# A change to a kernel

A Trainium2 kernel in raw Bass. Each change is traced through the code before it is run; then its result is given, and at the end why.

## The inputs

From the reference program:

~~~python
kernel_name = 'mk_flamingo_gated_d1_seqx_r4_92af99'
~~~

The reference program's inputs, by name, type and shape:

~~~text
x: float32 [4, 512, 512]
ctx_2048: float32 [4, 512, 512]
g_xattn: float32 [1]
g_ffn: float32 [1]
L0_xattn_Wq: float32 [512, 512]
L0_xattn_bq: float32 [512]
L0_xattn_Wk: float32 [512, 512]
L0_xattn_bk: float32 [512]
L0_xattn_Wv: float32 [512, 512]
L0_xattn_bv: float32 [512]
L0_xattn_Wo: float32 [512, 512]
L0_xattn_bo: float32 [512]
L0_ffn_weight: float32 [512, 512]
L0_ffn_scale_weight: float32 [512]
L0_ffn_bias: float32 [512]
~~~

## The kernel

This version passes the check below. Parts that the changes do not touch are left out, as marked.

~~~python
from contextlib import ExitStack
import concourse.bass as bass
from concourse import mybir
F32 = mybir.dt.float32
F32R = mybir.dt.float32r
ALU = mybir.AluOpType
ACT = mybir.ActivationFunctionType
AXIS_X = mybir.AxisListType.X
P = 128
B, S, D = 4, 512, 512
H, HD = 16, 32
KC = D // P
QH = P // HD
TILES = 2
TOK = TILES * P
CHUNKS = B * S // TOK
PER_B = S // TOK
OCT = 8
OCTS = P // OCT
PAIRS = OCT // 2
HT = H * TILES
BANK = 512
GROUPS = QH
# ... lines 24 to 35 stand in the diff
def gated_attention_kernel(nc, x, ctx_t, g_attn, g_ffn, wq_t, bq, wk_t, bk, wv_t, bv, wo_t, bo,
                           wf_t, scale, bf, v_scratch, out):
    stack = ExitStack()
    with stack:
        def sb(name, shape, dt=F32):
            return stack.enter_context(nc.sbuf_tensor(name, shape, dt))
        def psum(name, banks=1):
            return stack.enter_context(nc.psum_tensor(name, [P, banks * BANK], F32))
        def sem(name):
            return stack.enter_context(nc.semaphore(name))
        weights = {n: sb(f"{n}_parts", [P, 2, KC, D], F32R) for n in ("wv", "wq", "wk", "wo", "wf")}
        ident = sb("ident", [P, P])
        same_token = sb("same_token", [P, OCT])
        bq_col, bk_col = sb("bq_col", [P, KC]), sb("bk_col", [P, KC])
        bv_row, bo_row, bf_row = sb("bv_row", [P, D]), sb("bo_row", [P, D]), sb("bf_row", [P, D])
        scale_row = sb("scale_row", [P, D])
        gates = sb("gates", [P, 2])
        tanh_g = sb("tanh_g", [P, 2])
        minus_half = sb("minus_half", [P, TILES])
        x_norm = sb("x_norm", [P, TILES, D])
        x_res = sb("x_res", [P, TILES, D])
        stats = [sb(f"stats{i}", [P, TILES, 6]) for i in (1, 2)]
        moments = [sb(f"moments{i}", [P, TILES, 2]) for i in (1, 2)]
        var_eps = [sb(f"var_eps{i}", [P, TILES]) for i in (1, 2)]
        rstd = [sb(f"rstd{i}", [P, TILES]) for i in (1, 2)]
        ctx_raw = sb("ctx_raw", [P, KC, TOK])
        ctx_parts = sb("ctx_parts", [P, 2, KC, TOK], F32R)
        xa_parts = sb("xa_parts", [P, 2, KC, TOK], F32R)
        x2_parts = sb("x2_parts", [P, 2, KC, TOK], F32R)
        q_t, k_t = sb("q_t", [P, GROUPS, KC, GT]), sb("k_t", [P, GROUPS, KC, GT])
        v_or_norm = sb("v_or_norm", [P, TILES, D])
        v_rows = x2_norm = v_or_norm
        q_pad = sb("q_pad", [P, GROUPS, QH, KC, GT])
        k_rows = sb("k_rows", [P, QH, KC, GT])
        k_keys = sb("k_keys", [P, GT, H])
        v_keys = sb("v_keys", [P, TILES * OCTS, HD])
        turned = sb("turned", [P, OCTS, 2, 2, H])
        peak = sb("peak", [P, OCTS, 2])
        probs = sb("probs", [P, OCTS, 2, H])
        total = sb("total", [P, OCTS, 2])
        inv_total = sb("inv_total", [P, OCTS, 2])
# ... lines 77 to 82 stand in the diff
        w_raw = [w.rearrange("p (k n) -> p k n", k=KC) for w in (
            spread_flat[:, 0], spread_flat[:, 1], late[:].rearrange("p a n -> p (a n)"))]
        acc = [psum(f"acc{i}") for i in range(2)]
        turn_ps = [psum(f"turn_ps{i}") for i in range(2)]
        score_ps = [psum(f"score_ps{i}") for i in range(2)]
        attn_ps = psum("attn_ps", 2)
        last_tile = ((acc[1], slice(0, D // 2)), (attn_ps, slice(D // 2, D)))
        biases_in, bv_in, consts_in = sem("biases_in"), sem("bv_in"), sem("consts_in")
        x_in, res_in, ctx_in = sem("x_in"), sem("res_in"), sem("ctx_in")
        q_moved, k_moved, k_laid = sem("q_moved"), sem("k_moved"), sem("k_laid")
        q_saved = sem("q_saved")
# ... lines 94 to 99 stand in the diff
        ctx0_lo = sem("ctx0_lo")
        w_scaled, w_hi, w_lo = sem("w_scaled"), sem("w_hi"), sem("w_lo")
        v_mm, q_mm, k_mm, o_mm, f_mm = (sem(n) for n in ("v_mm", "q_mm", "k_mm", "o_mm", "f_mm"))
        score_mm, attn_mm, x1_turned, x2_turned = (
            sem(n) for n in ("score_mm", "attn_mm", "x1_turned", "x2_turned"))
        v_out, q_out, k_out, o_out, f_out, a_out = (
            sem(n) for n in ("v_out", "q_out", "k_out", "o_out", "f_out", "a_out"))
        x1_hi, x1_lo, x2_hi, x2_lo, ctx_hi, ctx_lo, at_hi, at_lo = (
# ... lines 108 to 114 stand in the diff
        n_rstd = [sem(f"n{i}_rstd") for i in (1, 2)]
        n_done = [sem(f"n{i}_done") for i in (1, 2)]
        res_biased, x2_biased = sem("res_biased"), sem("x2_biased")
        q_scratch = nc.dram_tensor("q_scratch", (P, KC * TOK), F32, kind="Internal").ap()
        k_scratch = nc.dram_tensor("k_scratch", (P, KC * TOK), F32, kind="Internal").ap()
        x_rows = x.rearrange("b s d -> (b s) d")
        out_rows = out.rearrange("b s d -> (b s) d")
        def tiles_of(rows, c):
            return rows[bass.ds(c * TOK, TOK), :].rearrange("(t p) n -> p t n", p=P)
        def by_rows(w):
            return w.rearrange("(k p) n -> p k n", p=P)
        W_ORDER = [("wk", wk_t, 0, (0, P, D // 2)), ("wq", wq_t, 1, (0, D // 2)), ("wv", wv_t, 2, (0, D // 2)),
                   ("wo", wo_t, 0, (0, D // 2)), ("wf", wf_t, 2, (0, D // 2))]
        WK, WQ, WV, WO, WF = range(len(W_ORDER))
# ... lines 129 to 134 stand in the diff
        block = stack.enter_context(nc.Block())
        def steps(engine, step, ahead=2):
            step(0)
            step(1)
            with engine.Fori(2, CHUNKS - ahead) as i:
                step(i)
            for i in range(CHUNKS - ahead, CHUNKS + 1):
                step(i)
        def exists(c):
            return not isinstance(c, int) or 0 <= c < CHUNKS
        def first(c):
# ... lines 146 to 155 stand in the diff
                reached(sp, x1_turned, TILES * c)
                sp.sem_inc(sp_passed, 1)
                sp.dma_start(x_norm[:], tiles_of(x_rows, c)).then_inc(x_in, DMA)
            def load_res(c):
                reached(sp, o_out, TILES * c)
                sp.sem_inc(sp_passed, 1)
                sp.dma_start(x_res[:], tiles_of(x_rows, c)).then_inc(res_in, DMA)
            def load_ctx(c):
                reached(sp, ctx_lo, c)
                if isinstance(c, int) and c == 1:
                    sp.wait_ge(ctx0_lo, 1)
                sp.sem_inc(sp_passed, 1)
                sp.dma_start(ctx_raw[:], ctx_t[:, bass.ds(c * TOK, TOK)].rearrange(
                    "(k p) n -> p k n", p=P)).then_inc(ctx_in, DMA)
            def save_q(c):
                sp.wait_ge(q_out, KC * (c + 1))
                reached(sp, q_moved, DMA * GROUPS * c)
# ... lines 173 to 182 left out
            def save_k(c):
                sp.wait_ge(k_out, KC * (c + 1))
                reached(sp, k_moved, DMA * GROUPS * c)
                sp.sem_inc(sp_passed, 1)
                sp.dma_start(k_scratch[:], k_t[:].rearrange("p t m n -> p (t m n)")).then_inc(k_saved, DMA)
            def load_k(c):
                sp.wait_ge(k_saved, DMA * (c + 1))
                sp.sem_inc(sp_passed, 1)
                reached(sp, k_laid, c)
                for t in range(GROUPS):
                    sp.dma_start(k_rows[HD * t:HD * (t + 1)].rearrange("p q m n -> p q (m n)"),
                                 k_scratch[:].rearrange("(q d) (t x) -> t d q x", q=QH, t=GROUPS)[t]
# ... lines 195 to 198 left out
                sp.dma_start(tiles_of(v_scratch, c), v_rows[:]).then_inc(v_saved, DMA)
            def load_v(c):
                sp.wait_ge(v_saved, DMA * (c + 1))
                reached(sp, attn_mm, 2 * c)
# ... lines 203 to 216 stand in the diff
                    if W_ORDER[m][2] == slot:
                        sp.wait_ge(w_lo, pieces_to(m, len(W_ORDER[m][3]) - 1))
                sp.dma_start(piece(w_raw[slot], n, j), piece(by_rows(w), n, j)).then_inc(w_in[n, j], DMA)
            load_ctx(0)
# ... lines 221 to 240 left out
            load_w(WF, 0)
            load_w(WF, 1)
            sp.dma_start(scale_row[:], scale.partition_broadcast(P)).then_inc(consts_in, DMA)
            for n_gate, dram in enumerate((g_attn, g_ffn)):
                sp.dma_start(gates[:, n_gate:n_gate + 1], dram.partition_broadcast(P)).then_inc(consts_in, DMA)
            for row, dram in ((bo_row, bo), (bf_row, bf)):
                sp.dma_start(row[:], dram.partition_broadcast(P)).then_inc(consts_in, DMA)
            load_v(0)
# ... lines 249 to 257 stand in the diff
                    save_k(i + 1)
                    load_k(i + 1)
                    save_q(i + 1)
                    load_q(i + 1)
                if exists(i + 1):
                    save_v(i + 1)
                if exists(i - 1) and not late_f(i - 1):
                    save_y(i - 1)
                if exists(i + 1):
                    load_v(i + 1)
                if exists(i + 3):
                    load_x(i + 3)
# ... lines 270 to 276 stand in the diff
                if user in ("v", "o", "f"):
                    pe.wait_ge({"v": v_out, "o": o_out, "f": f_out}[user], TILES * c + b + 1)
                elif user:
                    pe.wait_ge({"q": q_out, "k": k_out}[user], KC * c + 2 * (b + 1))
            def product(dst, left, right, low_ready=None):
                terms = [(k, a, b) for a, b in ((HI, HI), (HI, LO), (LO, HI)) for k in range(KC)]
                for n, (k, a, b) in enumerate(terms):
                    if low_ready and (k, a) == (0, LO):
# ... lines 285 to 295 stand in the diff
            def cols_layer(w, parts, done, prev, prev_c, w_new=None, between=None):
                for b in range(2):
                    bank_free(prev, prev_c, b)
                    for m in (2 * b, 2 * b + 1):
                        if between and m == 2:
                            between()
                        if w_new is not None and P * m in W_ORDER[w_new][3]:
                            pe.wait_ge(w_lo, pieces_to(w_new, W_ORDER[w_new][3].index(P * m)))
                        last = product(acc[b][:, TOK * (m % 2):TOK * (m % 2 + 1)],
                                       lambda a, k: weights[w][:, a, k, P * m:P * (m + 1)],
                                       lambda c, k: parts[:, c, k, :])
                    last.then_inc(done, 1)
            def turn(src, done, t):
                for k in range(KC):
                    last = pe.transpose(turn_ps[t][:, P * k:P * (k + 1)], src[:, t, P * k:P * (k + 1)], ident[:])
                last.then_inc(done, 1)
            def turn_x1(c, prev):
# ... lines 313 to 316 left out
            def turn_x2(c, prev, tiles=range(TILES)):
                for t in tiles:
                    pe.wait_ge(n_done[1], TILES * c + t + 1)
                    prev(t)
                    turn(x2_norm, x2_turned, t)
            def x1_read(c):
                return lambda t: pe.wait_ge(x1_lo, TILES * c + t + 1)
            def x2_read(c):
                return lambda t: pe.wait_ge(x2_lo, TILES * c + t + 1)
            def v_layer(c):
                rows_layer(ctx_parts, "wv", v_mm, lambda t: bank_free("q", c, t))
            def q_layer(c, w_new=None):
                pe.wait_ge(x1_lo, TILES * (c + 1))
                cols_layer("wq", xa_parts, q_mm, "k", c, w_new)
            def k_layer(c, prev, prev_c, w_new=None, between=None):
                pe.wait_ge(ctx_lo, c + 1)
                cols_layer("wk", ctx_parts, k_mm, prev, prev_c, w_new, between)
            def o_layer(c, prev, prev_c):
                def high_ready(t):
# ... lines 336 to 350 stand in the diff
                for b in range(2):
                    reached(pe, s_turned, 2 * c if isinstance(c, int) and c == 0 else 2 * c - 1 + b)
                    for o in range(ROUNDS_A_BANK):
                        for pair in range(PAIRS):
                            n = PAIRS * (ROUNDS_A_BANK * b + o) + pair
                            last = pe.matmul(
                                score_ps[b][HD * pair:HD * (pair + 1), P * o:P * (o + 1)],
                                k_keys[:, 2 * n:2 * n + 2].rearrange("p s g -> p (s g)"),
                                q_pad[:].rearrange("p t q m (n s) -> p (t q m) n s", s=2)[:, :, n],
                                start=True, stop=True)
                    last.then_inc(score_mm, 1)
            def attend(c):
# ... lines 363 to 369 stand in the diff
                            last = pe.matmul(
                                attn_ps[HD * t:HD * (t + 1), P * eight:P * (eight + 1)],
                                v_keys[:, GT // OCT * t + eight, :],
                                spread[:, GROUPS // TILES * eight + t // TILES, H * (t % TILES):H * (t % TILES + 1), :],
                                start=True, stop=True)
                    last.then_inc(attn_mm, 1)
            def keep_clock(count):
                for _ in range(count):
                    pe.matmul(score_ps[0][:, :P], ident[:], ident[:], start=True, stop=True)
            pe.wait_ge(consts_made, 1)
            keep_clock(WARM[0])
            pe.wait_ge(ctx0_lo, 1)
            k_layer(0, None, 0, w_new=WK, between=lambda: turn_x1(0, lambda t: None))
            q_layer(0, w_new=WQ)
            pe.wait_ge(w_lo, pieces_to(WV, 1))
            v_layer(0)
# ... lines 386 to 439 stand in the diff
                high(ctx_parts[:, HI], ctx_raw[:]).then_inc(ctx_hi, 1)
# ... lines 441 to 446 stand in the diff
                    if m % 2 == 0:
                        act.wait_ge(ready, 2 * c + m // 2 + 1)
                    nc.scalar.activation(
                        dst[:, :, m, :],
                        acc[m // 2][:, TOK * (m % 2):TOK * (m % 2 + 1)].rearrange("p (t n) -> p t n", t=GROUPS),
                        ACT.Identity, bias=bias[:, m:m + 1]).then_inc(done, 1)
# ... lines 453 to 456 left out
            def lay_keys(c):
                act.wait_ge(k_moved, DMA * GROUPS * (c + 1))
                reached(act, score_mm, 2 * c)
                nc.scalar.activation(k_keys[:].rearrange("p n (m q) -> p n m q", q=QH),
                                     k_rows[:].rearrange("p q m n -> p n m q"), ACT.Identity).then_inc(k_laid, 1)
            def attn_copy(c, tile):
                if tile == 0:
                    act.wait_ge(attn_mm, 2 * (c + 1))
                    reached(act, at_lo, TILES * c)
# ... lines 466 to 481 stand in the diff
                name, _, slot, _ = W_ORDER[n]
                if n == WF:
                    act.wait_ge(w_scaled, j + 1)
# ... lines 485 to 496 left out
            w_high(WO, 0)
            w_high(WO, 1)
            ctx_high(1)
# ... lines 500 to 507 stand in the diff
                    k_bias(i + 1)
                if first(i):
                    act.wait_ge(consts_in, 5 * DMA)
                    nc.scalar.activation(tanh_g[:], gates[:], ACT.Tanh).then_inc(gates_done, 1)
                if exists(i + 1):
                    q_bias(i + 1)
                if first(i):
                    w_high(WF, 0)
                    w_high(WF, 1)
                if exists(i):
                    attn_copy(i, 0)
# ... lines 519 to 529 stand in the diff
            steps(act, scalar_step)
        @block.vector
        def _(dve):
            def low(dst, src, hi):
                return nc.vector.tensor_tensor(dst, src, hi.bitcast(F32), ALU.subtract)
            def turned_lo(parts, hi_done, done, c, tiles=range(TILES)):
                for t in tiles:
                    dve.wait_ge(hi_done, TILES * c + t + 1)
                    n = slice(P * t, P * (t + 1))
                    low(parts[:, LO, :, n], turn_ps[t][:].rearrange("p (k n) -> p k n", k=KC),
                        parts[:, HI, :, n]).then_inc(done, 1)
            def row_stats(which, src, c, t):
                if which == 0 and t == 0:
                    dve.wait_ge(x_in, DMA * (c + 1))
                if which == 1:
                    dve.wait_ge(o_out, TILES * c + t + 1)
                nc.vector.bn_stats(stats[which][:, t, :], src[:, t, :]).then_inc(n_stats[which], 1)
            def variance(which, c, tiles):
                done = TILES * c + tiles[-1] + 1
                dve.wait_ge(n_stats[which], done)
                dve.sem_inc(dve_passed, 1)
                for t in tiles:
                    nc.vector.bn_aggr(moments[which][:, t, :], stats[which][:, t, :]).then_inc(n_aggr[which], 1)
                dve.wait_ge(n_aggr[which], done)
                t = slice(tiles[0], tiles[-1] + 1)
                nc.vector.tensor_scalar(var_eps[which][:, t], moments[which][:, t, 1], EPS, None,
                                        ALU.add).then_inc(n_eps[which], len(tiles))
            def norm_stats(which, src, c, tiles=(0, 1)):
                for t in tiles:
                    row_stats(which, src, c, t)
                variance(which, c, tiles)
            def norm_apply(which, src, dst, c, tiles=(0, 1)):
                dve.wait_ge(n_rstd[which], TILES * c + tiles[-1] + 1)
                for t in tiles:
                    nc.vector.tensor_scalar(dst[:, t, :], src[:, t, :], moments[which][:, t, 0:1],
# ... lines 565 to 575 stand in the diff
                nc.vector.tensor_tensor(raw, raw, scale_row[:, D // 2 * j:D // 2 * (j + 1)].unsqueeze(1)
                                        .broadcast_to([P, KC, D // 2]), ALU.mult).then_inc(w_scaled, 1)
            def w_low(n, j):
                name, _, slot, _ = W_ORDER[n]
                dve.wait_ge(w_hi, pieces_to(n, j))
                low(piece(weights[name][:, LO], n, j), piece(w_raw[slot], n, j),
                    piece(weights[name][:, HI], n, j)).then_inc(w_lo, 1)
            def v_bias(c, t):
                dve.wait_ge(v_mm, TILES * c + t + 1)
                if exists(c - 2):
                    dve.wait_ge(x2_turned, TILES * (c - 1))
                else:
                    reached(dve, v_saved, DMA * c)
                nc.vector.tensor_tensor(v_rows[:, t, :], acc[t][:], bv_row[:], ALU.add).then_inc(v_out, 1)
            def scores_turn(c):
                flat = turned[:].rearrange("p o a b g -> p (o a b g)")
                for b in range(2):
                    dve.wait_ge(score_mm, 2 * c + b + 1)
                    nc.vector.transpose(
                        flat[:, BANK * b:BANK * (b + 1)].rearrange("p (e s x) -> p e s x", s=2, x=HT),
                        score_ps[b][:].rearrange("p (e x s) -> p e s x", x=HT, s=2)).then_inc(s_turned, 1)
            def own(token):
                return turned[:, :, token, token, :]
            def softmax_a(c):
                dve.wait_ge(s_turned, 2 * (c + 1))
                for s in range(2):
                    nc.vector.tensor_reduce(peak[:, :, s], own(s), AXIS_X, ALU.max).then_inc(s_peak, 1)
                for s in range(2):
                    dve.wait_ge(s_peak, 2 * c + s + 1)
                    last = nc.vector.tensor_tensor(probs[:, :, s, :], own(s),
                                                   peak[:, :, s].unsqueeze(2).broadcast_to([P, OCTS, H]),
                                                   ALU.subtract)
                last.then_inc(s_sub, 1)
            def softmax_b(c):
                dve.wait_ge(s_exp, c + 1)
                nc.vector.tensor_reduce(total[:], probs[:], AXIS_X, ALU.add).then_inc(s_total, 1)
# ... lines 612 to 614 left out
                nc.vector.tensor_tensor(probs[:], probs[:], inv_total[:].unsqueeze(3).broadcast_to([P, OCTS, 2, H]),
                                        ALU.mult).then_inc(s_probs, 1)
                dve.wait_ge(s_probs, c + 1)
                nc.vector.transpose(probs_t[:].rearrange("p o c -> p (o c)"),
                                    probs[:].rearrange("p o s g -> p (o s g)")).then_inc(s_back, 1)
# ... lines 620 to 626 stand in the diff
                    same_token[:].unsqueeze(1).broadcast_to([P, n * HT, OCT]), ALU.mult).then_inc(spread_dve, 1)
            def attn_low(c, t):
# ... lines 629 to 646 stand in the diff
            w_low(WK, 0)
            w_low(WK, 1)
            norm_stats(0, x_norm, 0)
            norm_apply(0, x_norm, x_norm, 0)
# ... lines 651 to 656 left out
            norm_stats(0, x_norm, 1)
            norm_apply(0, x_norm, x_norm, 1)
# ... lines 659 to 664 left out
            def vector_step(i):
# ... lines 666 to 683 left out
                if first(i):
# ... lines 685 to 688 left out
                    for row, n in ((bo_row, 0), (bf_row, 1)):
                        nc.vector.tensor_scalar(row[:], row[:], tanh_g[:, n:n + 1], None,
                                                ALU.mult).then_inc(rows_scaled, 1)
                if exists(i - 1):
                    for t in range(TILES):
                        second_stats(i - 1, t)
                        second_apply(i - 1, t)
                if exists(i + 2):
                    norm_stats(0, x_norm, i + 2)
                    if first(i):
                        w_low(WF, 0)
                        w_low(WF, 1)
                    norm_apply(0, x_norm, x_norm, i + 2)
                if exists(i - 1):
                    turned_lo(x2_parts, x2_hi, x2_lo, i - 1)
                v_bias(i + 1, 0)
                v_bias(i + 1, 1)
                if not late_f(i - 1):
                    attn_low(i, 0)
                    attn_low(i, 1)
                    if exists(i - 1):
                        f_residual(i - 1, 0)
                        f_residual(i - 1, 1)
            def last_softmax_step(i):
                attn_low(i - 1, 0)
# ... lines 714 to 740 stand in the diff
            steps(dve, vector_step)
        @block.gpsimd
        def _(pool):
            def root(which, c, first=0, count=TILES):
                t = slice(first, first + count)
                pool.wait_ge(n_eps[which], TILES * c + first + count)
                nc.gpsimd.tensor_tensor(rstd[which][:, t], var_eps[which][:, t], minus_half[:, t],
                                        ALU.pow).then_inc(n_rstd[which], count)
            def ctx_low(c, first_k=0):
                pool.wait_ge(ctx_hi, c + 1)
                k = slice(first_k, KC)
                nc.gpsimd.tensor_tensor(ctx_parts[:, LO, k], ctx_raw[:, k], ctx_parts[:, HI, k].bitcast(F32),
                                        ALU.subtract).then_inc(ctx_lo, 1)
            def res_bias(c):
                pool.wait_ge(res_in, DMA * (c + 1))
                for t in range(TILES):
                    nc.gpsimd.tensor_tensor(x_res[:, t, :], x_res[:, t, :], bo_row[:], ALU.add
                                            ).then_inc(res_biased, 1)
# ... lines 759 to 775 stand in the diff
            nc.gpsimd.memset(same_token[:], 1.0).then_inc(made, 1)
            nc.gpsimd.memset(minus_half[:], -0.5).then_inc(made, 1)
            pool.wait_ge(made, 3)
            nc.gpsimd.affine_select(out=ident[:], in_=ident[:], compare_op=ALU.not_equal, fill=1.0, base=0,
                                    pattern=[[-1, P]], channel_multiplier=1).then_inc(consts_made, 1)
            nc.gpsimd.affine_select(out=same_token[:], in_=same_token[:], compare_op=ALU.is_ge, fill=0.0, base=0,
                                    pattern=[[-H, OCT]], channel_multiplier=1).then_inc(made, 1)
            pool.wait_ge(made, 4)
            nc.gpsimd.affine_select(out=same_token[:], in_=same_token[:], compare_op=ALU.is_ge, fill=0.0,
                                    base=H - 1, pattern=[[H, OCT]], channel_multiplier=-1).then_inc(consts_made, 1)
            ctx_low(0, KC // 2)
            root(0, 0)
            nc.gpsimd.memset(q_pad[:], 0.0).then_inc(zeroed, 1)
            root(0, 1)
            ctx_low(1)
# ... lines 791 to 797 stand in the diff
                    root(1, i - 1, 1, 1)
                if exists(i + 2):
                    root(0, i + 2)
                if exists(i - 1):
                    x2_bias(i - 1)
                if exists(i):
                    if first(i):
# ... lines 805 to 809 left out
def kernel(**inputs):
# ... lines 811 to 815 left out
    def cols(v):
# ... lines 817 to 837 left out
~~~

## The check

Each version is built for the chip and then run in the instruction-level simulator with its race detector on. The run must end, and the outputs must be finite and agree with the reference within bounds. A version can fail by a data race, a semaphore race, a deadlock, NaN or inf, wrong values, a read of memory that it has not written, or a refusal by the build. The simulator fills memory that was never written with NaN and refuses most reads of bytes that still belong to an earlier tile.

## Change 1, to the kernel above

~~~diff
--- before.py
+++ after.py
@@ -24,12 +24,12 @@
 GT = TOK // GROUPS
 ROUNDS_A_BANK = BANK // (2 * GROUPS * H)
 POOL_OCTS = 6
-LAST_POOL_OCTS = 8
+ACT_TOKENS = OCT // 2
 EPS = 1e-5
 HI, LO = 0, 1
 DMA = 16
 MOVES = GROUPS * QH
-WARM = (12, 6, 0, 2, 4, 3)
+WARM = (12, 6)
 def reached(engine, semaphore, value):
     if not (isinstance(value, int) and value <= 0):
         engine.wait_ge(semaphore, value)
@@ -77,6 +77,7 @@
         probs_t = sb("probs_t", [P, OCTS, HT])
         spread = sb("spread", [P, OCTS, HT, OCT])
         late = sb("late", [P, 2, TOK * KC])
+        x2_spare = sb("x2_spare", [P, TILES, D])
         attn_t = late[:, 0].rearrange("p (k n) -> p k n", k=KC)
         x2 = late[:, 1].rearrange("p (t n) -> p t n", t=TILES)
         spread_flat = spread[:].rearrange("p o h t -> p (o h t)").rearrange("p (s w) -> p s w", s=2)
@@ -94,6 +95,7 @@
         k_saved = sem("k_saved")
         v_saved, v_in = sem("v_saved"), sem("v_in")
         y_saved = [sem(f"y_saved{t}") for t in range(TILES)]
+        y_spare_saved = sem("y_spare_saved")
         sp_passed, dve_passed = sem("sp_passed"), sem("dve_passed")
         zeroed, consts_made, gates_done, rows_scaled = (
             sem("zeroed"), sem("consts_made"), sem("gates_done"), sem("rows_scaled"))
@@ -108,7 +110,8 @@
             sem(n) for n in ("x1_hi", "x1_lo", "x2_hi", "x2_lo", "ctx_hi", "ctx_lo", "at_hi", "at_lo"))
         s_turned, s_peak, s_sub, s_exp, s_total, s_inv, s_probs, s_back = (
             sem(n) for n in ("s_turned", "s_peak", "s_sub", "s_exp", "s_total", "s_inv", "s_probs", "s_back"))
-        spread_dve, spread_pool = sem("spread_dve"), sem("spread_pool")
+        spread_dve, spread_pool, spread_act = sem("spread_dve"), sem("spread_pool"), sem("spread_act")
+        a_out_dve = sem("a_out_dve")
         n_stats = [sem(f"n{i}_stats") for i in (1, 2)]
         n_aggr = [sem(f"n{i}_aggr") for i in (1, 2)]
         n_eps = [sem(f"n{i}_eps") for i in (1, 2)]
@@ -129,6 +132,10 @@
         def piece(w, n, j):
             starts = (*W_ORDER[n][3], D)
             return w[:, :, starts[j]:starts[j + 1]]
+        def attn_rows(t, q):
+            return attn_t[HD * q:HD * (q + 1), :, GT * t:GT * (t + 1)].rearrange("p m (o e) -> p m o e", e=OCT)
+        def attn_block(t, q):
+            return attn_ps[HD * t:HD * (t + 1), :].rearrange("p (o q m e) -> p q m o e", q=QH, m=KC, e=OCT)[:, q]
         def pieces_to(n, j):
             return sum(len(W_ORDER[m][3]) for m in range(n)) + j + 1
         w_in = {(n, j): sem(f"{w[0]}_in{j}") for n, w in enumerate(W_ORDER) for j in range(len(w[3]))}
@@ -146,10 +153,21 @@
             return isinstance(c, int) and c == 0
         def final(c):
             return isinstance(c, int) and c == CHUNKS - 1
-        def pool_octs(c):
-            return LAST_POOL_OCTS if final(c) else POOL_OCTS
         def late_f(c):
             return isinstance(c, int) and c == CHUNKS - 3
+        def x2_of(c):
+            return x2_spare if isinstance(c, int) and c == CHUNKS - 2 else x2
+        def f_banks(c, t):
+            if final(c) and t == TILES - 1:
+                return last_tile
+            if isinstance(c, int) and c >= CHUNKS - 3:
+                return ((score_ps[t], slice(0, D)),)
+            return ((acc[t], slice(0, D)),)
+        def copies(c, tile, engine):
+            if not final(c):
+                return range(QH) if engine == "act" else ()
+            own = 3 if tile == 0 else 2
+            return range(own) if engine == "act" else range(own, QH)
         @block.sync
         def _(sp):
             def load_x(c):
@@ -203,14 +221,13 @@
                 sp.sem_inc(sp_passed, 1)
                 sp.dma_start(v_keys[:], v_scratch[bass.ds(c * TOK, TOK), :].rearrange(
                     "(o t) (g d) -> (t g) o d", t=OCT, d=HD)).then_inc(v_in, DMA)
-            def save_y(c):
-                for t in range(TILES):
-                    for n, (_, cols) in enumerate(
-                            last_tile if final(c) and t == TILES - 1 else ((None, slice(0, D)),)):
+            def save_y(c, tiles=range(TILES)):
+                for t in tiles:
+                    for n, (_, cols) in enumerate(f_banks(c, t)):
                         sp.wait_ge(f_out, TILES * c + t + n + 1)
                         sp.sem_inc(sp_passed, 1)
-                        sp.dma_start(out_rows[bass.ds(c * TOK + P * t, P), cols], x2[:, t, cols]
-                                     ).then_inc(y_saved[t], DMA)
+                        sp.dma_start(out_rows[bass.ds(c * TOK + P * t, P), cols], x2_of(c)[:, t, cols]
+                                     ).then_inc(y_saved[t] if x2_of(c) is x2 else y_spare_saved, DMA)
             def load_w(n, j):
                 _, w, slot, _ = W_ORDER[n]
                 for m in range(n):
@@ -249,9 +266,11 @@
             load_x(2)
             def sync_step(i):
                 if late_f(i - 2):
-                    save_y(i - 2)
+                    save_y(i - 2, (0,))
                 if exists(i):
                     load_res(i)
+                if late_f(i - 2):
+                    save_y(i - 2, (1,))
                 if exists(i + 2):
                     load_ctx(i + 2)
                 if exists(i + 1):
@@ -270,7 +289,8 @@
             steps(sp, sync_step, ahead=3)
             sp.wait_ge(v_saved, DMA * CHUNKS)
             for t in range(TILES):
-                sp.wait_ge(y_saved[t], DMA * (CHUNKS + (len(last_tile) - 1 if t == TILES - 1 else 0)))
+                sp.wait_ge(y_saved[t], DMA * (CHUNKS - 1 + (len(last_tile) - 1 if t == TILES - 1 else 0)))
+            sp.wait_ge(y_spare_saved, DMA * TILES)
         @block.tensor
         def _(pe):
             def bank_free(user, c, b):
@@ -285,11 +305,11 @@
                         low_ready()
                     last = pe.matmul(dst, left(a, k), right(b, k), start=(n == 0), stop=(n == len(terms) - 1))
                 return last
-            def rows_layer(parts, w, done, high_ready, low_ready=None, halves=False):
-                for t in range(TILES):
+            def rows_layer(parts, w, done, high_ready, low_ready=None, banks=lambda t: ((acc[t], slice(0, D)),),
+                           tiles=range(TILES)):
+                for t in tiles:
                     high_ready(t)
-                    for n, (bank, cols) in enumerate(
-                            last_tile if halves and t == TILES - 1 else ((acc[t], slice(0, D)),)):
+                    for n, (bank, cols) in enumerate(banks(t)):
                         product(bank[:, cols], lambda a, k: parts[:, a, k, P * t:P * (t + 1)],
                                 lambda b, k: weights[w][:, b, k, cols],
                                 (lambda: low_ready(t)) if low_ready and n == 0 else None).then_inc(done, 1)
@@ -336,15 +356,26 @@
                     pe.wait_ge(at_hi, TILES * c + t + 1)
                     bank_free(prev, prev_c, t)
                 rows_layer(xa_parts, "wo", o_mm, high_ready, lambda t: pe.wait_ge(at_lo, TILES * c + t + 1))
-            def f_layer(c, prev, prev_c, in_tile_0=None):
+            def f_layer(c, prev, prev_c):
                 def high_ready(t):
                     pe.wait_ge(x2_hi, TILES * c + t + 1)
                     bank_free(prev, prev_c, t)
+                rows_layer(x2_parts, "wf", f_mm, high_ready, lambda t: pe.wait_ge(x2_lo, TILES * c + t + 1))
+            def late_f_tile(c, t, within=None):
+                def high_ready(t):
+                    pe.wait_ge(x2_hi, TILES * c + t + 1)
+                    if late_f(c):
+                        pe.wait_ge(s_turned, TILES * (CHUNKS - 1) + t + 1)
+                    elif final(c) and t == TILES - 1:
+                        pe.wait_ge(o_out, TILES * CHUNKS)
+                        pe.wait_ge(at_hi, TILES * CHUNKS)
+                    else:
+                        pe.wait_ge(f_out, TILES * (c - 1) + t + 1)
                 def low_ready(t):
-                    if in_tile_0 and t == 0:
-                        in_tile_0()
+                    if within:
+                        within()
                     pe.wait_ge(x2_lo, TILES * c + t + 1)
-                rows_layer(x2_parts, "wf", f_mm, high_ready, low_ready, halves=final(c))
+                rows_layer(x2_parts, "wf", f_mm, high_ready, low_ready, lambda t: f_banks(c, t), (t,))
             def score(c):
                 pe.wait_ge(q_moved, DMA * GROUPS * (c + 1))
                 pe.wait_ge(k_laid, c + 1)
@@ -363,7 +394,11 @@
                 pe.wait_ge(v_in, DMA * (c + 1))
                 reached(pe, a_out, MOVES * c)
                 for b, spread_done in enumerate((spread_dve, spread_pool)):
-                    pe.wait_ge(spread_done, c + 1)
+                    if final(c) and b == 0:
+                        pe.wait_ge(spread_dve, c + 1)
+                        pe.wait_ge(spread_act, 1)
+                    elif not final(c):
+                        pe.wait_ge(spread_done, c + 1)
                     for o in range(ROUNDS_A_BANK):
                         for t in range(GROUPS):
                             eight = ROUNDS_A_BANK * b + o
@@ -386,54 +421,60 @@
             turn_x1(1, x1_read(0))
             keep_clock(WARM[1])
             def tensor_step(i):
-                if exists(i):
-                    score(i)
-                if late_f(i - 2):
-                    f_layer(i - 2, "v", i)
+                if final(i - 1):
+                    return last_tensor_step(i)
+                score(i)
+                if final(i):
+                    late_f_tile(i - 2, 0)
+                    o_layer(i - 1, "v", i)
+                    late_f_tile(i - 2, 1)
+                    turn_x2(i - 1, x2_read(i - 2), (0,))
+                    attend(i)
+                    return
                 if exists(i - 1):
                     if not exists(i - 2):
                         pe.wait_ge(w_lo, pieces_to(WO, 1))
                     o_layer(i - 1, *(("f", i - 2) if exists(i - 2) else ("v", i)))
-                if exists(i + 1):
-                    k_layer(i + 1, *(("o", i - 1) if exists(i - 1) else ("v", i)))
-                    q_layer(i + 1)
-                if exists(i):
-                    attend(i)
-                if exists(i + 1):
-                    if exists(i - 1):
-                        turn_x2(i - 1, x1_read(i + 1))
-                    v_layer(i + 1)
-                    if exists(i - 1) and not late_f(i - 1):
-                        if not exists(i - 2):
-                            pe.wait_ge(w_lo, pieces_to(WF, 1))
-                        f_layer(i - 1, "v", i + 1)
-                else:
-                    keep_clock(WARM[2 * (i - CHUNKS) + 4])
-                    turn_x2(i - 1, x2_read(i - 2), (0,))
-                    keep_clock(WARM[2 * (i - CHUNKS) + 5])
-                    f_layer(i - 1, "o", i - 1, lambda: turn_x2(i - 1, x2_read(i - 2), (1,)))
+                k_layer(i + 1, *(("o", i - 1) if exists(i - 1) else ("v", i)))
+                q_layer(i + 1)
+                attend(i)
+                if exists(i - 1):
+                    turn_x2(i - 1, x1_read(i + 1))
+                v_layer(i + 1)
+                if exists(i - 1) and not late_f(i - 1):
+                    if not exists(i - 2):
+                        pe.wait_ge(w_lo, pieces_to(WF, 1))
+                    f_layer(i - 1, "v", i + 1)
                 if exists(i + 2):
                     turn_x1(i + 2, x2_read(i - 1) if exists(i - 1) else x1_read(i + 1))
+            def last_tensor_step(i):
+                late_f_tile(i - 2, 0, lambda: turn_x2(i - 2, x2_read(i - 3), (1,)))
+                o_layer(i - 1, "o", i - 2)
+                late_f_tile(i - 2, 1, lambda: turn_x2(i - 1, x2_read(i - 2), (0,)))
+                late_f_tile(i - 1, 0, lambda: turn_x2(i - 1, x2_read(i - 2), (1,)))
+                late_f_tile(i - 1, 1)
             steps(pe, tensor_step)
         @block.scalar
         def _(act):
             def high(dst, src):
                 return nc.scalar.activation(dst, src, ACT.Identity)
-            def turned_hi(parts, ready, done, c, free):
-                for t in range(TILES):
+            def turned_hi(parts, ready, done, c, free, tiles=range(TILES)):
+                for t in tiles:
                     act.wait_ge(ready, TILES * c + t + 1)
-                    free()
+                    free(t)
                     high(parts[:, HI, :, P * t:P * (t + 1)],
                          turn_ps[t][:].rearrange("p (k n) -> p k n", k=KC)).then_inc(done, 1)
             def x1_high(c):
-                def free():
+                def free(t):
                     if exists(c - 2):
                         act.wait_ge(o_mm, TILES * (c - 1))
                     else:
                         reached(act, q_mm, 2 * c)
                 turned_hi(xa_parts, x1_turned, x1_hi, c, free)
-            def x2_high(c):
-                turned_hi(x2_parts, x2_turned, x2_hi, c, lambda: reached(act, f_mm, TILES * c))
+            def x2_high(c, tiles=range(TILES)):
+                def free(t):
+                    reached(act, f_mm, TILES * (c - 1) + t + 1 if isinstance(c, int) and c > 0 else TILES * c)
+                turned_hi(x2_parts, x2_turned, x2_hi, c, free, tiles)
             def ctx_high(c):
                 act.wait_ge(ctx_in, DMA * (c + 1))
                 reached(act, v_mm, 2 * c)
@@ -441,6 +482,13 @@
             def exp(c):
                 act.wait_ge(s_sub, c + 1)
                 nc.scalar.activation(probs[:], probs[:], ACT.Exp).then_inc(s_exp, 1)
+            def spread_some(c):
+                act.wait_ge(s_back, c + 1)
+                act.wait_ge(attn_mm, 2 * c)
+                for e in range(ACT_TOKENS):
+                    last = nc.scalar.activation(spread[:, :, :, e], probs_t[:], ACT.Identity,
+                                                scale=same_token[:, e:e + 1])
+                last.then_inc(spread_act, 1)
             def cols_bias(c, dst, bias, ready, taken, each, done):
                 reached(act, taken, each * c)
                 for m in range(KC):
@@ -466,16 +514,16 @@
                     if first(c):
                         act.wait_ge(w_lo, pieces_to(WF, 1))
                 for t in range(tile * GROUPS // TILES, (tile + 1) * GROUPS // TILES):
-                    for q in range(QH):
-                        nc.scalar.activation(
-                            attn_t[HD * q:HD * (q + 1), :, GT * t:GT * (t + 1)]
-                            .rearrange("p m (o e) -> p m o e", e=OCT),
-                            attn_ps[HD * t:HD * (t + 1), :].rearrange(
-                                "p (o q m e) -> p q m o e", q=QH, m=KC, e=OCT)[:, q], ACT.Identity).then_inc(a_out, 1)
+                    for q in copies(c, tile, "act"):
+                        nc.scalar.activation(attn_rows(t, q), attn_block(t, q), ACT.Identity).then_inc(a_out, 1)
             def attn_high(c, tile):
                 if tile == 0:
                     act.wait_ge(q_mm, 2 * (c + 2) if exists(c + 1) else 2 * CHUNKS)
-                act.wait_ge(a_out, MOVES * c + MOVES // TILES * (tile + 1))
+                if final(c):
+                    act.wait_ge(a_out, MOVES * c + sum(2 * len(copies(c, t, "act")) for t in range(tile + 1)))
+                    act.wait_ge(a_out_dve, sum(2 * len(copies(c, t, "dve")) for t in range(tile + 1)))
+                else:
+                    act.wait_ge(a_out, MOVES * c + MOVES // TILES * (tile + 1))
                 high(xa_parts[:, HI, :, P * tile:P * (tile + 1)],
                      attn_t[:, :, P * tile:P * (tile + 1)]).then_inc(at_hi, 1)
             def w_high(n, j):
@@ -500,8 +548,19 @@
             x1_high(1)
             lay_keys(0)
             def scalar_step(i):
-                if exists(i):
-                    exp(i)
+                if final(i - 1):
+                    x2_high(i - 1)
+                    return
+                exp(i)
+                if final(i):
+                    spread_some(i)
+                    x2_high(i - 1, (0,))
+                    attn_copy(i, 0)
+                    attn_high(i, 0)
+                    attn_copy(i, 1)
+                    attn_high(i, 1)
+                    x2_high(i - 1, (1,))
+                    return
                 if exists(i + 1):
                     if not first(i):
                         x1_high(i + 1)
@@ -519,11 +578,11 @@
                 if exists(i - 1):
                     x2_high(i - 1)
                 if exists(i):
-                    attn_copy(i, 1)
+                    attn_high(i, 0)
                 if exists(i + 1):
                     lay_keys(i + 1)
                 if exists(i):
-                    attn_high(i, 0)
+                    attn_copy(i, 1)
                     attn_high(i, 1)
                 if exists(i + 2):
                     ctx_high(i + 2)
@@ -565,11 +624,11 @@
                                             rstd[which][:, t:t + 1], ALU.subtract, ALU.mult
                                             ).then_inc(n_done[which], 1)
             def second_stats(c, t):
-                norm_stats(1, x2, c, (t,))
+                norm_stats(1, x2_of(c), c, (t,))
             def second_apply(c, t):
                 if t == 0:
                     dve.wait_ge(v_saved, DMA * (c + 2 if exists(c + 1) else CHUNKS))
-                norm_apply(1, x2, x2_norm, c, (t,))
+                norm_apply(1, x2_of(c), x2_norm, c, (t,))
             def scale_w(j):
                 dve.wait_ge(w_in[WF, j], DMA)
                 raw = piece(w_raw[W_ORDER[WF][2]], WF, j)
@@ -620,7 +679,15 @@
             def spread_first(c):
                 dve.wait_ge(s_back, c + 1)
                 reached(dve, attn_mm, 2 * c)
-                n = OCTS - pool_octs(c)
+                if final(c):
+                    nc.vector.tensor_tensor(
+                        spread[:, :, :, ACT_TOKENS:].rearrange("p o h t -> p (o h) t"),
+                        probs_t[:].rearrange("p o h -> p (o h)").unsqueeze(2).broadcast_to(
+                            [P, OCTS * HT, OCT - ACT_TOKENS]),
+                        same_token[:, ACT_TOKENS:].unsqueeze(1).broadcast_to([P, OCTS * HT, OCT - ACT_TOKENS]),
+                        ALU.mult).then_inc(spread_dve, 1)
+                    return
+                n = OCTS - POOL_OCTS
                 nc.vector.tensor_tensor(
                     spread[:, :n].rearrange("p o h t -> p (o h) t"),
                     probs_t[:, :n].rearrange("p o h -> p (o h)").unsqueeze(2).broadcast_to([P, n * HT, OCT]),
@@ -629,18 +696,25 @@
                 dve.wait_ge(at_hi, TILES * c + t + 1)
                 n = slice(P * t, P * (t + 1))
                 low(xa_parts[:, LO, :, n], attn_t[:, :, n], xa_parts[:, HI, :, n]).then_inc(at_lo, 1)
+            def attn_some(c, tile):
+                if tile == 0:
+                    dve.wait_ge(attn_mm, 2 * (c + 1))
+                    dve.wait_ge(at_lo, TILES * c)
+                for t in range(tile * GROUPS // TILES, (tile + 1) * GROUPS // TILES):
+                    for q in copies(c, tile, "dve"):
+                        nc.vector.tensor_copy(attn_rows(t, q), attn_block(t, q)).then_inc(a_out_dve, 1)
             def f_residual(c, t):
                 dve.wait_ge(x2_biased, TILES * c + t + 1)
-                for n, (bank, cols) in enumerate(
-                        last_tile if final(c) and t == TILES - 1 else ((acc[t], slice(0, D)),)):
+                for n, (bank, cols) in enumerate(f_banks(c, t)):
                     dve.wait_ge(f_mm, TILES * c + t + n + 1)
-                    nc.vector.scalar_tensor_tensor(x2[:, t, cols], bank[:, cols], tanh_g[:, 1:2], x2[:, t, cols],
-                                                   ALU.mult, ALU.add).then_inc(f_out, 1)
+                    nc.vector.scalar_tensor_tensor(x2_of(c)[:, t, cols], bank[:, cols], tanh_g[:, 1:2],
+                                                   x2_of(c)[:, t, cols], ALU.mult, ALU.add).then_inc(f_out, 1)
             def o_residual(c, t):
-                reached(dve, y_saved[t], DMA * c)
+                if x2_of(c) is x2:
+                    reached(dve, y_saved[t], DMA * (c - 1 if final(c) else c))
                 dve.wait_ge(o_mm, TILES * c + t + 1)
                 dve.wait_ge(res_biased, TILES * c + t + 1)
-                nc.vector.scalar_tensor_tensor(x2[:, t, :], acc[t][:], tanh_g[:, 0:1], x_res[:, t, :],
+                nc.vector.scalar_tensor_tensor(x2_of(c)[:, t, :], acc[t][:], tanh_g[:, 0:1], x_res[:, t, :],
                                                ALU.mult, ALU.add).then_inc(o_out, 1)
             dve.wait_ge(ctx_hi, 1)
             low(ctx_parts[:, LO, :KC // 2], ctx_raw[:, :KC // 2], ctx_parts[:, HI, :KC // 2]).then_inc(ctx0_lo, 1)
@@ -714,27 +788,30 @@
                 attn_low(i - 1, 1)
                 f_residual(i - 2, 0)
                 softmax_b(i)
-                f_residual(i - 2, 1)
-                spread_first(i)
                 o_residual(i - 1, 0)
                 second_stats(i - 1, 0)
+                spread_first(i)
+                second_apply(i - 1, 0)
                 o_residual(i - 1, 1)
-                second_apply(i - 1, 0)
                 second_stats(i - 1, 1)
                 turned_lo(x2_parts, x2_hi, x2_lo, i - 1, (0,))
                 second_apply(i - 1, 1)
+                f_residual(i - 2, 1)
+                attn_some(i, 0)
+                attn_some(i, 1)
+                attn_low(i, 0)
+                f_residual(i - 1, 0)
+                attn_low(i, 1)
                 turned_lo(x2_parts, x2_hi, x2_lo, i - 1, (1,))
-                for t in range(TILES):
-                    f_residual(i - 1, t)
-                    attn_low(i, t)
             def last_step(i):
                 o_residual(i - 1, 0)
                 second_stats(i - 1, 0)
                 second_apply(i - 1, 0)
                 o_residual(i - 1, 1)
                 second_stats(i - 1, 1)
+                second_apply(i - 1, 1)
                 turned_lo(x2_parts, x2_hi, x2_lo, i - 1, (0,))
-                second_apply(i - 1, 1)
+                f_residual(i - 2, 1)
                 turned_lo(x2_parts, x2_hi, x2_lo, i - 1, (1,))
                 f_residual(i - 1, 0)
                 f_residual(i - 1, 1)
@@ -759,17 +836,17 @@
             def x2_bias(c):
                 for t in range(TILES):
                     pool.wait_ge(n_done[1], TILES * c + t + 1)
-                    nc.gpsimd.tensor_tensor(x2[:, t, :], x2[:, t, :], bf_row[:], ALU.add
+                    nc.gpsimd.tensor_tensor(x2_of(c)[:, t, :], x2_of(c)[:, t, :], bf_row[:], ALU.add
                                             ).then_inc(x2_biased, 1)
             def spread_last(c):
                 pool.wait_ge(s_back, c + 1)
                 reached(pool, attn_mm, 2 * c)
-                first = OCTS - pool_octs(c)
+                first = OCTS - POOL_OCTS
                 nc.gpsimd.tensor_tensor(
                     spread[:, first:].rearrange("p o h t -> p (o h) t"),
                     probs_t[:, first:].rearrange("p o h -> p (o h)").unsqueeze(2).broadcast_to(
-                        [P, pool_octs(c) * HT, OCT]),
-                    same_token[:].unsqueeze(1).broadcast_to([P, pool_octs(c) * HT, OCT]),
+                        [P, POOL_OCTS * HT, OCT]),
+                    same_token[:].unsqueeze(1).broadcast_to([P, POOL_OCTS * HT, OCT]),
                     ALU.mult).then_inc(spread_pool, 1)
             made = sem("made")
             nc.gpsimd.memset(ident[:], 0.0).then_inc(made, 1)
@@ -791,7 +868,7 @@
             pool.wait_ge(w_lo, pieces_to(WO, 1))
             pool.wait_ge(consts_made, 2)
             def pool_step(i):
-                if exists(i):
+                if exists(i) and not final(i):
                     spread_last(i)
                 if exists(i - 1):
                     root(1, i - 1, 0, 1)
~~~

### Trace

1. Hunks in order. Constants: `LAST_POOL_OCTS` goes, `ACT_TOKENS` = 4 arrives, `WARM` shrinks to two entries. New buffer `x2_spare` [P,2,512]; new semaphores `y_spare_saved`, `spread_act`, `a_out_dve`. Helpers: `attn_rows`, `attn_block`, `x2_of`, `f_banks`, `copies`. SP: `save_y` takes tiles and the spare; `sync_step` splits chunk 5's save around `load_res`; end waits are recounted. PE: `rows_layer` takes banks and tiles, `late_f_tile` is new, `attend` changes its waits for chunk 7, `tensor_step` is rewritten with `last_tensor_step`. ACT: per-tile `x2_high`, `spread_some`, split `attn_copy`, `attn_high` on two counts, loop order changed, new tails. DVE: spare-aware `second_*`, `f_residual`, `o_residual`, last `spread_first`, `attn_some`, reordered tails. Pool: `x2_bias` on the spare, no spread for chunk 7.

2. Space. CHUNKS = 8, GT = 64, HT = 32. In KiB: weights 80, rows 8, x_norm and x_res 8, ctx_raw 4, three part buffers 24, q_t and k_t 8, v_or_norm 4, q_pad 16, k_rows, k_keys, v_keys 12, turned 4, probs and probs_t 4, spread 16, late 8, spare 4, ident 0.5, small ones under 1. The sum is about 201 of roughly 208 usable, so it fits.

3. Which steps are static? PE, ACT and the printed DVE steps use `steps(..., ahead=2)`: 0, 1, Fori 2..5, then 6, 7, 8. SP uses ahead=3. `x2_of`, `f_banks` and `late_f` test `isinstance(c, int)`; chunks 6 and 7 are reached as i-1 with i = 7, 8, and chunk 5 as i-1 at i = 6. All are Python ints. A loop variable falls to `x2` and `acc`, as intended.

4. Does attend(7) have all of `spread`? ACT writes `spread[:, :, :, e]` for e = 0..3 from `probs_t[:]`, both [P,16,32]; DVE writes `ACT_TOKENS:`, 4..7, over all octs. `attend` waits `spread_dve` ≥ 8 and `spread_act` ≥ 1 before both banks' matmuls. The `spread_act` increment rides the last of four ACT instructions, and the Trainium skill calls ScalarE's queue strict FIFO. The WAR against attend(6) is `act.wait_ge(attn_mm, 2 * c)` = 14. The new ACT read of `same_token` follows Pool through `attn_mm`: PE waited `spread_pool`, and Pool waited `consts_made` ≥ 2. The two writers touch disjoint words.

5. PE step 7. `score(7)`, then `late_f_tile(5, 0)` into `score_ps[0]` waits x2_hi 11 and s_turned 15, so the score bank is read out first; tile 1 waits s_turned 16. o_layer(6) waits v_out 15 and 16, at_hi and at_lo 13 and 14; attn_low(6) stands at the head of the DVE tail. `turn_x2(6, tile 0)` waits n_done[1] 13, which needs `second_apply(6, 0)`; that sits behind `spread_first(7)`, which needs only s_back 8 and attn_mm 14. No cycle.

6. PE step 8. late_f_tile(6,0): x2_hi 13 comes from ACT after `spread_some`; f_out 11 from f_residual(5,0). Inside it turn_x2(6,1) needs n_done 14: second_apply(6,1) follows turned_lo(6,0), needing x2_hi 13 only. o_layer(7) needs at_lo 15 and 16 and o_out 13 and 14. late_f_tile(6,1) needs f_out 12 and x2_hi 14; turn_x2(7,0) inside needs n_done 15, from last_step after o_mm 15, already issued. late_f_tile(7,0): x2_hi 15, f_out 13, turn_x2(7,1) with n_done 16 and x2_lo 14. late_f_tile(7,1): o_out 16 and at_hi 16. DVE's f_residual(6,1) needs f_mm 14, whose `within` needs nothing later on DVE. The circle does not close on itself.

7. `x2_parts` reuse. x2_high(6,0) waits f_mm 2·5+0+1 = 11; (6,1) waits 12; chunk 7 waits 13 and 14. PE's f_mm order is 11..15, then 16, 17 for the two halves. DVE's low writes wait x2_hi, thus inherit these. In the loop the wait is 2c, all earlier tiles.

8. `x2_norm` reuse. second_apply(7,0) overwrites rows that turn_x2(6,0) read; DVE passed x2_hi 13 in turned_lo(6,(0,)), hence x2_turned 13. second_apply(7,1) comes after turned_lo(6,(1,)), x2_hi 14.

9. Saves. `y_saved[0]` totals 7 chunks, `y_saved[1]` 7 plus one extra half, and the spare 2·16 = 32, equal to the final waits. o_residual(7) waits 16·6 = 96, chunks 0..5, before rewriting `x2`. The spare is first written by o_residual(6), which writes every column, before any read. SP step 7: f_out 11, then load_res(7) on o_out 14, then f_out 12; DVE does o_residual(6,1) before f_residual(5,1), matching. save_y(6) then blocks only SP's own later saves.

10. Attention copies for chunk 7. ACT takes q 0..2 then 0..1, DVE q 3 then 2..3. a_out must reach 112+6 = 118 then 122; a_out_dve 2 then 6: 2 groups × 1, then 2 × 2. The counts agree. Shapes are [32,4,8,8] on both sides. DVE waits attn_mm 16 and at_lo 14 before writing `attn_t`; `attn_low` follows at_hi, so it sees both writers.

11. Can ACT and DVE meet in `attn_ps`? `attn_block(t, q)` takes quadrant t with o spanning both banks. ACT's t=0, q=0 and DVE's t=0, q=3 both start on attn_mm 16, and nothing orders them. The Trainium skill (PSUM) says ACT and VectorE reads of one bank × quadrant collide on silicon, even at different columns. Both accesses are reads of disjoint columns, so no byte is written and read out of order; PE's next write to the bank waits at_hi 16, which covers both readers. Whether the simulator reports a read-read meeting is not shown by the code. This stays the open risk.

12. ACT loop order. `attn_high(i, 0)` now precedes lay_keys(i+1) and attn_copy(i,1). It waits a_out 16c+8, the count of tile 0's copies, and q_mm 2(c+2), issued before attend(i). lay_keys needs score_mm of chunk i, already done. It closes.

13. DVE lines 666-683, holding the branch into the tail, and some Pool lines are left out; the printed calls imply scores_turn and softmax_a for chunk 7 come before the tail.

14. Weighing: counts, buffers and the last two steps agree. The riskiest new access is DVE's read of `attn_ps` beside ACT's; for values it is closed by `act.wait_ge(a_out_dve, ...)`, but as a bank conflict it is not ordered. A checker that counts read against read would report B; with no write involved, a pass is somewhat likelier.

Verdict before the run: it passes the check (chance of passing: 62 in 100).

### Result

The version failed with a data race.

~~~text
PsumBankConflict: PSUM bank conflict (core 0): DVE READ(attn_ps) and the earlier Activation READ(attn_ps) both use PSUM bank 6, partitions 0-31, and nothing orders them: the earlier instruction is Activation instruction #260 and engine DVE is only synchronized with Activation instructions through #259.
Prior Instruction I-2243 : ACT Activation wait:S[at_lo]>=14 out=[dt.float32@late_set:[[2048, 32], [256, 4], [1, 64]]] in=[dt.float32@attn_ps_set:[[1024, 32], [8, 4], [128, 8], [1, 8]], 0, 1, 0] func=ActivationFunctionType.Identity  update:S[a_out]++1
Current Instruction I-2718 : DVE TensorCopy wait:S[at_lo]>=14 out=[dt.float32@late_set+196608:[[2048, 32], [256, 4], [1, 64]]] in=[dt.float32@attn_ps_set+96:[[1024, 32], [8, 4], [128, 8], [1, 8]]]  update:S[a_out_dve]++1
~~~

## Trying a fix

Step 11 found it: bank 6, partitions 0-31, ACT's q=0 read (I-2243) and DVE's q=3 read at +96 (I-2718) are unordered. `copies` splits every group by q, in both tiles; a repair can give each engine whole groups, which are separate quadrants.

~~~diff
--- before.py
+++ after.py
@@ -165,8 +165,8 @@
             return ((acc[t], slice(0, D)),)
         def copies(c, tile, engine):
+            groups = range(tile * GROUPS // TILES, (tile + 1) * GROUPS // TILES)
             if not final(c):
-                return range(QH) if engine == "act" else ()
-            own = 3 if tile == 0 else 2
-            return range(own) if engine == "act" else range(own, QH)
+                return groups if engine == "act" else ()
+            return groups[:1] if engine == "act" else groups[1:]
         @block.sync
         def _(sp):
@@ -514,6 +514,6 @@
                     if first(c):
                         act.wait_ge(w_lo, pieces_to(WF, 1))
-                for t in range(tile * GROUPS // TILES, (tile + 1) * GROUPS // TILES):
-                    for q in copies(c, tile, "act"):
+                for t in copies(c, tile, "act"):
+                    for q in range(QH):
                         nc.scalar.activation(attn_rows(t, q), attn_block(t, q), ACT.Identity).then_inc(a_out, 1)
             def attn_high(c, tile):
@@ -521,6 +521,6 @@
                     act.wait_ge(q_mm, 2 * (c + 2) if exists(c + 1) else 2 * CHUNKS)
                 if final(c):
-                    act.wait_ge(a_out, MOVES * c + sum(2 * len(copies(c, t, "act")) for t in range(tile + 1)))
-                    act.wait_ge(a_out_dve, sum(2 * len(copies(c, t, "dve")) for t in range(tile + 1)))
+                    act.wait_ge(a_out, MOVES * c + sum(QH * len(copies(c, t, "act")) for t in range(tile + 1)))
+                    act.wait_ge(a_out_dve, sum(QH * len(copies(c, t, "dve")) for t in range(tile + 1)))
                 else:
                     act.wait_ge(a_out, MOVES * c + MOVES // TILES * (tile + 1))
@@ -701,6 +701,6 @@
                     dve.wait_ge(attn_mm, 2 * (c + 1))
                     dve.wait_ge(at_lo, TILES * c)
-                for t in range(tile * GROUPS // TILES, (tile + 1) * GROUPS // TILES):
-                    for q in copies(c, tile, "dve"):
+                for t in copies(c, tile, "dve"):
+                    for q in range(QH):
                         nc.vector.tensor_copy(attn_rows(t, q), attn_block(t, q)).then_inc(a_out_dve, 1)
             def f_residual(c, t):
~~~

For chunk 7 ACT reads groups 0 and 2, DVE groups 1 and 3, so no quadrant of `attn_ps` is shared. The waits become `a_out` 116 and 120, `a_out_dve` 4 and 8, matching four copies per engine and tile. Earlier chunks keep 16 ACT copies. No buffer is added. The remaining risk is a later fault in the rewritten last two steps, which this stop hid; their printed waits appear to close. Chance of passing: 85 in 100.

The patched version passed the check.

The run confirms that the bank conflict is gone and that the new counts close; the patched version was not run on a chip. The patch cures the fault: the reads can still overlap, in separate quadrants, with no wait added between the engines. It gives up the ten-to-six sharing of chunk 7's copies for eight each. Both loops and both waits changed together, so no hunk is proven alone. The check asked for no other repair.

## Why change 1 failed

The deciding rule is on the Trainium skill's PSUM page: two engines on one bank × quadrant collide, ScalarE read against VectorE read included, even at disjoint columns. If the reads overlap in time a chip is harmed too: `PSUM_COLLISION`, with mostly wrong data. Before the change only ACT copied the attention result out of `attn_ps`, so these copies had no VectorE copy to meet; DVE's read of it for `last_tile` waits for a later matmul.

The trace in hindsight. Step 11 found the pair, the quadrant and the missing order, and cited the deciding rule. It then left the case as an open risk, noting that "Both accesses are reads of disjoint columns", which that rule makes irrelevant. Step 14 took it, unchecked, as somewhat likelier that a checker would pass read against read; `attn_block(t, q)`, with both engines looping over the same `t`, already settled the conflict. Its phrase "for values it is closed by `act.wait_ge(a_out_dve, ...)`" is also false for a chip: that wait comes after the copies, so it neither keeps the reads apart nor repairs what colliding reads return.

Step 6 is true but incomplete: `turn_x2(7,0)` inside `late_f_tile(6,1)` also needs `x2_lo` 13 for its bank, where the step gives n_done 15. The DVE order serves both: `turned_lo` for chunk 6, tile 0, stands in the tail before `last_step`, and `second_apply(i - 1, 0)` comes before `f_residual(i - 2, 1)` in `last_step`. So its no-deadlock finding stands, which the patched version's pass supports.

To carry over. When a change splits PSUM evacuation between ScalarE and VectorE, compute each access's bank and 32-partition quadrant. Unordered accesses by two different engines that share both are a conflict, read against read included, whatever columns they touch.
